# A change to a kernel

A Trainium2 kernel in raw Bass. Each change is traced through the code before it is run; then its result is given, and at the end why.

## The inputs

From the reference program:

~~~python
kernel_name = 'mk_gnn_preln_d4_gnn_r16_60fa2c'
~~~

The reference program's inputs, by name, type and shape:

~~~text
x: float32 [6250, 16]
src: int32 [206250]
dst: int32 [206250]
edge_attr_16: float32 [206250, 16]
edge_attr_8: float32 [206250, 8]
edge_type_90: int32 [206250]
L0_gnn_W1: float32 [16, 32]
L0_gnn_b1: float32 [32]
L0_gnn_W2: float32 [32, 16]
L0_gnn_b2: float32 [16]
L1_gnn_W_msg: float32 [16, 256]
L1_gnn_b_msg: float32 [256]
L1_gnn_W_attn: float32 [16, 256]
L1_gnn_b_attn: float32 [256]
L2_gnn_Ws: float32 [16, 16]
L2_gnn_Wa: float32 [1, 48]
L2_gnn_weight: float32 [30, 16, 16]
L2_gnn_w_comp: float32 [90, 30]
L3_gnn_root_w: float32 [16, 16]
L3_gnn_root_b: float32 [16]
L3_gnn_edge_w: float32 [8, 256]
L3_gnn_edge_b: float32 [256]
~~~

## The kernel

This version passes the check below. Parts that the changes do not touch are left out, as marked.

~~~python
import concourse.bass as bass
from concourse import mybir
from contextlib import ExitStack
N, E, F = 6250, 206250, 16
P = 125
C = E // P
J = N // P
R = 90
NB = 30
D8 = 8
BL = 50
NBL = C // BL
HALF = (NBL - 1) // 2
# ... lines 14 to 20 left out
CH = F * F
ROW = 3 * CH
AR = 35200
KX = 6 * F + 3
TW = F + 1
K9 = D8 + 1
PW = F * K9
BIG = 1e38
FAR = 1.0e6
EPS = 1e-5
# ... lines 31 to 48 stand in the diff
    ALU, ACT, AX = mybir.AluOpType, mybir.ActivationFunctionType, mybir.AxisListType
    X = AX.X
    ctx = ExitStack()
    with ctx:
        def sb(name, shape, dt=f32):
            return ctx.enter_context(nc.sbuf_tensor(name, shape, dt))
        def dram(name, shape, dt=f32):
            return nc.dram_tensor(name, shape, dt).ap()
        sems = {}
        def S(name):
            if name not in sems:
# ... lines 60 to 75 stand in the diff
        h = sb("h", [P, J, F])
# ... lines 77 to 80 left out
        keep = sb("keep", [P, C])
        gate_e = sb("gate_e", [P, C])
# ... lines 83 to 96 left out
        ident = sb("ident", [128, 128])
# ... lines 98 to 102 left out
        small = sb("small", [128, 1060])
# ... lines 104 to 109 left out
        srci = sb("srci", [P, C], i32)
        irel = sb("irel", [P, C], i32)
# ... lines 112 to 118 stand in the diff
        headb = sb("headb", [P, 2 * F])
        arena = sb("arena", [128, AR])
        def ar(a, n):
            return arena[0:P, a:a + n]
        SR = ar(22400, 2 * BL * 2 * F)
        EA = ar(25600, 2 * BL * F)
        def one_hots(L, ats):
            return [ar(at, NG * q * QW // 2).bitcast(bf16).rearrange("p (g c) -> p g c", g=NG)
                    for at, q in zip(ats, CHUNKS[L])]
        def codes(L, ats):
            return [arena[:, at:at + XP[L] * P // 2].bitcast(fp16) for at in ats]
# ... lines 130 to 153 stand in the diff
        XT = arena[0:KX, o:o + 3 * B1 * P // 2].bitcast(bf16).rearrange("p (s c) -> p s c", s=3); o += 3 * B1 * P // 2
        W6 = arena[0:KX, o:o + CH].bitcast(bf16); o += CH
# ... lines 156 to 173 left out
        typi = ar(o, C).bitcast(i32); o += C
# ... lines 175 to 180 left out
        lnum = ar(o, C).bitcast(i32); o += C
        work = ar(o, C).bitcast(i32); o += C
# ... lines 183 to 190 stand in the diff
        XN = ar(8000, J * 48).bitcast(bf16).rearrange("p (j k) -> p j k", k=6 * F)
        NT6 = arena[0:6 * F, 10500:10500 + J * P // 2].bitcast(bf16)
        WR6 = arena[0:6 * F, 13700:13700 + R * TW // 2].bitcast(bf16)
        WRB = arena[0:F, 14500:14500 + 3 * R * TW // 2].bitcast(bf16).rearrange("p (a c) -> p a c", a=3)
        NS = ar(20000, J * 2 * F)
        nodeT = arena[0:F, 22000:22000 + J * P]
        PS = ctx.enter_context(nc.psum_tensor("PS", [128, 4096], f32))
# ... lines 198 to 200 left out
        d_end = dram("d_end", [N, 1], i32)
        d_kr = dram("d_kr", [E, 2])
# ... lines 203 to 208 stand in the diff
        d_nn = dram("d_nn", [N, PW])
        d_run = {k: dram(f"d_run_{k}", [E, WIDTH[k]]) for k in NARROW}
# ... lines 211 to 223 left out
        def blocks(step, half, fori):
            step(0, 0, 0, True)
            step(1, 1, 0, True)
            with fori(1, half) as k:
                step(2 * k, 0, k, False)
                step(2 * k + 1, 1, k, False)
            step(2 * half, 0, half, False)
        def lagged(step, half, fori):
            step(0, 0, 0, True, None)
            step(1, 1, 0, True, (0, 0, 0, True))
            step(2, 0, 1, False, (1, 1, 0, True))
            with fori(1, half - 1) as k:
                step(2 * k + 1, 1, k, False, (2 * k, 0, k, False))
                step(2 * k + 2, 0, k + 1, False, (2 * k + 1, 1, k, False))
            step(2 * half - 1, 1, half - 1, False, (2 * half - 2, 0, half - 1, False))
            step(2 * half, 0, half, False, (2 * half - 1, 1, half - 1, False))
# ... lines 240 to 250 left out
        def _(sp):
# ... lines 252 to 285 left out
            sp.dma_start(nodes(d_end), endpos[:, :]).then_inc(S("d_end"), 16)
# ... lines 287 to 296 stand in the diff
            sp.dma_start(w3[:, 0:PW].rearrange("i (o k) -> i o k", k=K9)[:, :, D8:K9],
                         A["L3_gnn_edge_b"].rearrange("(o i) -> i o", i=F).unsqueeze(2), allow_slow_non_contiguous=True).then_inc(S("l_w3"), 16)
            sp.dma_start(w3[:, PW:PW + F], A["L3_gnn_root_w"]).then_inc(S("l_w3"), 16)
            sp.wait_ge(S("l_w3"), 16 * 10)
            for a in range(LANES):
# ... lines 302 to 315 stand in the diff
                        sp.dma_start(EA[:, s * BL * F:(s + 1) * BL * F],
                                     ea16[:, bass.ds(b * (BL * F), BL * F)]).then_inc(S(f"ea_{s}"), 16)
# ... lines 318 to 335 left out
            for part in range(3):
                sp.dma_start(W6[6 * F + part:6 * F + part + 1, :], W1B[F:F + 1, part, :]).then_inc(S("l_w6"), 16)
            sp.wait_ge(S("wrel"), 1)
            sp.dma_start(d_w.rearrange("a r o -> r a o"), small[0:R, 640:896].rearrange("r (a o) -> r a o", a=F))\
                .then_inc(S("d_w"), 16)
            sp.wait_ge(S("d_w"), 16)
            sp.dma_start(wk[:, :].rearrange("i (r c) -> i r c", c=TW)[:, :, 0:F],
                         d_w.rearrange("a r o -> (a r o)").rearrange("(r i o) -> i r o", i=F, o=F)).then_inc(S("l_wk"), 16)
            sp.wait_ge(S("h_soft"), 1)
            sp.dma_start(nodes(d_feat), flat(h)).then_inc(S("tab_soft"), 16)
            sp.wait_ge(S("x6_0"), 16 * (5 * HALF + 3))
            sp.wait_ge(S("x6_1"), 16 * (5 * HALF + 2))
            def features(b, s):
                sp.dma_start(XT[:, s, :], d_x6[:, bass.ds(b * (B1 * P), B1 * P)]).then_inc(S(f"soft_x{s}"), 16)
# ... lines 350 to 352 left out
            def put(b, s, a, t, n):
                wide_dma(sp, edges_w(d_soft[a])[:, bass.ds(b * (B1 * CH) + t * CH, n * CH)],
                         XS[:, s, a, t:t + n, :].rearrange("p t c -> p (t c)"), f"soft_s{s}")
            def store(b, s, done):
                sp.wait_ge(S("soft_sum"), (B1 - 1) * b + B1 // 2)
                put(b, s, 1, 0, B1 // 2)
                put(b, s, 2, 0, B1 // 2)
                put(b, s, 0, 0, B1)
                sp.wait_ge(S("soft_done"), done)
                put(b, s, 1, B1 // 2, B1 // 2)
                put(b, s, 2, B1 // 2, B1 // 2)
# ... lines 364 to 402 left out
        def _(gp):
# ... lines 404 to 408 left out
            gp.affine_select(out=ident[:, :], in_=ident[:, :], compare_op=ALU.not_equal, fill=1.0,
                             base=0, pattern=[[-1, 128]], channel_multiplier=1).then_inc(S("id"), 1)
# ... lines 411 to 426 left out
            gp.wait_ge(S("d_end"), 16)
            gp.wait_ge(S("l_fd"), 16)
            gather(head_pos[:, :], d_end, first_dst[:, :], "g_head")
            def narrow(L):
# ... lines 431 to 437 stand in the diff
                w = WIDTH[L]
                gp.wait_ge(S("n_r0"), upto(L, "r0", 16 * (HALF + 1)))
                gp.wait_ge(S("n_r1"), upto(L, "r1", 16 * HALF))
# ... lines 441 to 480 left out
        def _(act):
            def store_runs(L):
                w = WIDTH[L]
                run = edges_w(d_run[L])
                return lambda b, s: act.dma_start(run[:, bass.ds(b * (BL * w), BL * w)],
                                                  SR[:, s * BL * w:(s + 1) * BL * w]).then_inc(S(f"n_r{s}"), 16)
            act.wait_ge(S("l_dst"), 32)
            act.dma_start(first_dst[:, :], edges(A["dst"])[:, 0:1], allow_slow_non_contiguous=True).then_inc(S("l_fd"), 16)
# ... lines 489 to 504 stand in the diff
                if not first:
                    act.wait_ge(S("n_run"), upto("nn", "run", b - 1))
                act.activation(E9[:, s, :, 0:D8], EA[:, s * BL * D8:(s + 1) * BL * D8].rearrange("p (t k) -> p t k", k=D8),
                               ACT.Copy).then_inc(S("n_e9"), 1)
# ... lines 509 to 520 left out
            def picked(L):
                store = store_runs(L)
                x6 = L == "conv1"
# ... lines 524 to 530 stand in the diff
                            act.wait_ge(S("n_run"), upto(L, "run", b - 2))
                        put(L, last[0], last[1])
                    if last and x6:
                        for g in (1, 2, 3, 4):
                            x6_out(*last, g)
                    if last:
                        act.wait_ge(S("n_run"), upto(L, "run", last[0] + 1))
                        store(last[0], last[1])
# ... lines 539 to 545 stand in the diff
                    for g in range(5):
# ... lines 547 to 558 stand in the diff
            for n in range((J + 3) // 4):
# ... lines 560 to 594 left out
            for j in range(J):
                for n in range(2):
                    act.wait_ge(S("rel_mm"), 3 * j + n + 1)
                    if j >= 4:
                        act.wait_ge(S(f"rel_t{j % 4}"), 32 * (j // 4))
# ... lines 600 to 606 stand in the diff
                w = min(4, J - 4 * n) * P
                act.activation(nodeT[:, n * 500:n * 500 + w], PS[0:F, (n % 2) * 512:(n % 2) * 512 + w],
                               ACT.Copy).then_inc(S("t3_ev"), 1)
# ... lines 610 to 620 left out
        def _(pe):
            pe.wait_ge(S("cst"), 1)
            pe.wait_ge(S("id"), 2)
            pe.wait_ge(S("l_w"), 16 * 11)
# ... lines 625 to 642 stand in the diff
                      start=True, stop=True).then_inc(S("wrel_p"), 1)
# ... lines 644 to 673 left out
            def pick(L, b, q, start):
                c0, nq = CHUNKS[L][0], NQ[L]
                i = int(q >= c0)
                at = (q - i * c0) * QW
# ... lines 678 to 683 left out
                for n, g in enumerate((0, NG - 1, *range(1, NG - 1))):
                    w = min(LANES, J - g * LANES) * F
                    for part in range(PARTS):
                        ins = pe.matmul(PS[0:w, 2048 + (q % 3) * 512:2048 + (q % 3) * 512 + QW],
                                        TB[:, part, g * LANES * F:g * LANES * F + w], OH[L][i][:, g, at:at + QW],
# ... lines 689 to 695 stand in the diff
                    lanes = MK[L][:, q % 3, t % Q4 * P:(t % Q4 + 1) * P]
# ... lines 697 to 708 stand in the diff
                def step(b, s, k, first, last):
                    for q in range(nq):
                        pick(L, b, q, not last)
                        if q >= 2:
                            sum_lanes(L, b, q - 2, not last)
                        elif last:
# ... lines 715 to 723 stand in the diff
            pe.wait_ge(S("x6_ev"), 5 * NBL)
            carries("conv1", 0)
# ... lines 726 to 734 left out
            for j in range(J):
                at = 2048 + (j // 32) * 512 + (j % 32) * F
# ... lines 737 to 797 left out
            for j in range(J):
                for n in range(3):
# ... lines 800 to 805 left out
                    pe.matmul(PS[0:P, bank:bank + 510], NT6[:, j * P:(j + 1) * P], WR6[:, n * 510:(n + 1) * 510],
# ... lines 807 to 812 stand in the diff
            pe.wait_ge(S("t3_ev"), (J + 3) // 4)
            for n in range((J + 2) // 3):
                if n >= 2:
                    pe.wait_ge(S("nn_ev"), n - 1)
                for j in range(3 * n, min(3 * n + 3, J)):
                    at = 1024 + (n % 2) * 512 + (j % 3) * (PW + F)
# ... lines 819 to 824 left out
        def _(dve):
            v = nc.vector
            count = [0]
            def link(ins):
                count[0] += 1
                ins.then_inc(S("dve"), 1)
                dve.wait_ge(S("dve"), count[0])
            def bc(ap, n):
                return ap.unsqueeze(2).broadcast_to([ap.shape[0], ap.shape[1], n])
            def mid(ap, n):
                return ap.unsqueeze(1).broadcast_to([ap.shape[0], n, ap.shape[1]])
# ... lines 836 to 861 left out
            link(v.tensor_scalar(pnum, pnum, 16, None, ALU.logical_shift_right))
# ... lines 863 to 876 stand in the diff
            link(v.tensor_tensor(w2v, g2v, bc(ncol[:, :], SUB), ALU.is_lt))
# ... lines 878 to 904 left out
            v.tensor_copy(carryT[0:F, 0:P], small[0:F, 17:18].broadcast_to([F, P])).then_inc(S("wa"), 1)
# ... lines 906 to 916 stand in the diff
            v.tensor_copy(small[0:R, 640:640 + F * F], PS[0:R, 2560:2560 + F * F]).then_inc(S("wrel"), 1)
            v.tensor_scalar(diag[:, :], ident[0:P, 0:P], one_run[:, 0:1], None, ALU.mult).then_inc(S("diag"), 1)
# ... lines 919 to 921 left out
            def norm(name, done):
# ... lines 923 to 933 left out
                if done:
                    ins.then_inc(S(done), 1)
# ... lines 936 to 973 stand in the diff
                dve.wait_ge(S("n_tt"), upto(L, "tt", 1))
                link(v.tensor_copy(small[0:w, 920:920 + P], PS[0:w, 3072:3072 + P]))
                v.tensor_tensor_scan(carryT[0:w, 1:P + 1], runT[0:w, :], small[0:w, 920:920 + P], 0.0,
                                     ALU.mult, ALU.add).then_inc(S("n_cs"), 1)
                dve.wait_ge(S("n_cb"), upto(L, "cb", 1))
                dve.wait_ge(S("n_hg"), upto(L, "hg", 16))
                v.tensor_tensor(headb[:, 0:w], headb[:, 0:w], PS[0:P, 3584:3584 + w], ALU.add).then_inc(S("n_merged"), 1)
                dve.wait_ge(S("n_ns"), upto(L, "ns", 16 * J))
                ns = NS[:, 0:J * w].rearrange("p (j c) -> p j c", j=J)
                link(v.tensor_tensor(ns, ns, bc(has[:, :], w), ALU.mult))
                return ns
            def split_edges(b, s, k, first):
# ... lines 986 to 988 left out
                own = S("n_dve")
# ... lines 990 to 1004 left out
                own_link(v.tensor_tensor(r1, a, mid(gv, BL), ALU.mult))
# ... lines 1006 to 1016 stand in the diff
                    for c in range(lo, hi):
                        ins = v.tensor_scalar(OH[L][i][:, c, :], PI[L][s][0:P, at:at + n], lane[0:P, c:c + 1], None, ALU.is_equal)
                    if hi == NG:
                        ins.then_inc(S("n_oh"), 1)
                def mask(b, s, q, start):
                    dve.wait_ge(S("n_acc"), upto(L, "acc", nq * b + q + 1))
                    if q >= 3:
                        dve.wait_ge(S("n_sum"), upto(L, "sum", nq * b + q - 2))
                    elif not start:
                        dve.wait_ge(S("n_sum"), upto(L, "sum", nq * (b - 1) + nq - 2 + (q - nq) % 3))
                    v.scalar_tensor_tensor(MK[L][:, q % 3, :], LI[L][s][:, q * QW:(q + 1) * QW], lane[:, NG:NG + 1],
                                           PS[:, 2048 + (q % 3) * 512:2048 + (q % 3) * 512 + QW],
# ... lines 1029 to 1035 stand in the diff
                            dve.wait_ge(S("n_run"), upto(L, "run", b))
# ... lines 1037 to 1047 stand in the diff
                        dve.wait_ge(S("n_e9"), b + 1)
                    dve.wait_ge(S("n_sum"), upto(L, "sum", nq * b + (TRI * u + TRI - 1) // Q4 + 1))
                    at = (u % 4) * 512
                    v.tensor_tensor(TM[:, u * TRI * PW:(u + 1) * TRI * PW].rearrange("p (t o k) -> p t o k", t=TRI, k=K9),
                                    PS[0:P, at:at + TRI * PW].rearrange("p (t o k) -> p t o k", t=TRI, k=K9),
                                    E9[:, s, NP[L] + u * TRI:NP[L] + (u + 1) * TRI, :].unsqueeze(2).broadcast_to([P, TRI, F, K9]),
# ... lines 1054 to 1068 stand in the diff
                    if L == "nn" and last:
# ... lines 1070 to 1096 left out
                    if L == "conv1":
# ... lines 1098 to 1103 stand in the diff
                link(v.tensor_copy(TB[:, 0, :], h0))
                link(v.tensor_tensor(t1, h0, TB[:, 0, :], ALU.subtract))
                link(v.tensor_copy(TB[:, 1, :], t1))
# ... lines 1107 to 1118 stand in the diff
            norm("ln1", None)
            v.tensor_tensor(h[:, :, :], h[:, :, :], bc(dinv[:, :], F), ALU.mult).then_inc(S("h_conv1"), 1)
            dve.wait_ge(S("h_conv1"), 1)
            dve.wait_ge(S("d_kr"), 32)
            ns = picked("conv1")
# ... lines 1124 to 1131 left out
            ns = picked("conv2")
# ... lines 1133 to 1227 left out
            for part, m in ((HG, 0), (CB, 1)):
                two = part[:, CH:ROW].rearrange("p (a c) -> p a c", a=2)
                link(v.tensor_tensor(two, two, mid(HM[:, m, :], 2), ALU.mult))
            link(v.tensor_tensor(HG[:, CH:ROW], HG[:, CH:ROW], CB[:, CH:ROW], ALU.add))
            v.tensor_copy(HG[:, 0:CH], HM[:, 2, :]).then_inc(S("soft_merged"), 1)
            dve.wait_ge(S("l_wk"), 16)
            for n in range(3):
                v.tensor_copy(WRB[:, n, :], wk[:, :]).then_inc(S("wk_parts"), 1)
                dve.wait_ge(S("wk_parts"), n + 1)
                if n < 2:
# ... lines 1238 to 1260 left out
            for j in range(J):
# ... lines 1262 to 1264 left out
                bank = 1024 + ((3 * j + 2) % 6) * 512
# ... lines 1266 to 1272 stand in the diff
            dve.wait_ge(S("rel_nodes"), 1)
# ... lines 1274 to 1278 left out
            ns = picked("nn")
# ... lines 1280 to 1296 left out
~~~

## The check

Each version is built for the chip and then run in the instruction-level simulator with its race detector on. The run must end, and the outputs must be finite and agree with the reference within bounds. A version can fail by a data race, a semaphore race, a deadlock, NaN or inf, wrong values, a read of memory that it has not written, or a refusal by the build. The simulator fills memory that was never written with NaN and refuses most reads of bytes that still belong to an earlier tile.

## Change 1, to the kernel above

~~~diff
--- before.py
+++ after.py
@@ -31,18 +31,21 @@
 NARROW = ("conv1", "conv2", "rel", "nn")
 WIDTH = {"conv1": F, "conv2": F, "rel": 2 * F, "nn": F}
 GROW = {"conv1": F, "conv2": F, "rel": TW, "nn": PW}
-PICKED = ("conv1", "conv2", "nn")
+PICKED = NARROW
 ROOTS = ("deg", "ln1", "ln2", "ln3", "ln4")
 PARTS = 3
 LANES = 8
 NG = (J + LANES - 1) // LANES
 Q4 = 4
-CHUNKS = {"conv1": (3, 3), "conv2": (4, 3), "nn": (3, 3)}
+CHUNKS = {"conv1": (3, 3), "conv2": (4, 3), "rel": (3, 3), "nn": (3, 3)}
 NQ = {L: sum(c) for L, c in CHUNKS.items()}
 XP = {L: Q4 * n for L, n in NQ.items()}
 NP = {L: BL - n for L, n in XP.items()}
 TRI = 3
 NTRI = XP["nn"] // TRI
+NPAIR = XP["rel"] // 2
+HC = XP["rel"] // 2
+PUTS = {"conv1": 1, "conv2": 1, "rel": 2, "nn": 0}
 QW = Q4 * P
 def graph_layers(nc, A, out):
     f32, i32, bf16, fp16 = mybir.dt.float32, mybir.dt.int32, mybir.dt.bfloat16, mybir.dt.float16
@@ -60,16 +63,16 @@
                 sems[name] = ctx.enter_context(nc.semaphore(name))
             return sems[name]
         def pooled(L):
-            return NP[L] if L in PICKED else BL
+            return NP[L]
         def total(L, key):
-            pe = int(L in PICKED)
-            nq = NQ[L] if pe else 0
+            nq = NQ[L]
+            codes = 48 if L == "rel" else 32
             return {"g0": 16 * pooled(L) * (HALF + 1), "g1": 16 * pooled(L) * HALF,
                     "r0": 16 * (HALF + 1), "r1": 16 * HALF, "run": NBL, "hg": 16, "hs": 16,
                     "ns": 16 * J, "merged": 1, "tt": 1, "cs": 1, "cb": 1,
-                    "code0": 32 * (HALF + 1) * pe, "code1": 32 * HALF * pe, "tb": pe,
-                    "oh": 2 * NBL * pe, "acc": nq * NBL, "mk": nq * NBL,
-                    "sum": nq * NBL, "put": NBL * pe}[key]
+                    "code0": codes * (HALF + 1), "code1": codes * HALF, "tb": 1,
+                    "oh": 2 * NBL, "acc": nq * NBL, "mk": nq * NBL,
+                    "sum": nq * NBL, "put": PUTS[L] * NBL}[key]
         def upto(L, key, value):
             return value + sum(total(M, key) for M in NARROW[:NARROW.index(L)])
         x = sb("x", [P, J, F])
@@ -112,7 +115,9 @@
         TB = sb("TB", [P, PARTS, J * F], bf16)
         lane = sb("lane", [128, NG + 1])
         lanei = sb("lanei", [128, 2], i32)
-        fold = sb("fold", [128, F])
+        fold = sb("fold", [128, TW])
+        foldt = sb("foldt", [F, 128])
+        wt = sb("wt", [R, PARTS, CH], bf16)
         foldw = sb("foldw", [128, PW])
         w3 = sb("w3", [F, PW + F])
         carryT = sb("carryT", [128, 128])
@@ -130,24 +135,31 @@
         def masks(at):
             return arena[:, at:at + 3 * QW].rearrange("p (s c) -> p s c", s=3)
         GC = ar(0, 2 * BL * F).rearrange("p (s t w) -> p s t w", s=2, t=BL)
-        GR = ar(0, 2 * BL * TW).rearrange("p (s t w) -> p s t w", s=2, t=BL)
+        GR = ar(0, 2 * NP["rel"] * TW).rearrange("p (s t w) -> p s t w", s=2, t=NP["rel"])
+        HW = ar(900, BL * TW).rearrange("p (t w) -> p t w", t=BL)
+        HS = ar(1760, 2 * XP["rel"] * TW).rearrange("p (s t w) -> p s t w", s=2, t=XP["rel"])
+        TR2 = ar(4940, HC * CH)
+        OT = [arena[0:R, at:at + HC * P // 2].bitcast(bf16) for at in (8012, 8762)]
+        TI = [arena[:, at:at + XP["rel"] * P // 2].bitcast(fp16) for at in (30100, 31600)]
         GN = ar(0, 2 * NP["nn"] * PW).rearrange("p (s t w) -> p s t w", s=2, t=NP["nn"])
         GB = {"conv1": GC, "conv2": GC, "rel": GR, "nn": GN}
         X6 = ar(3200, BL * 50).bitcast(bf16).rearrange("p (c k) -> p c k", k=100)
         X6T = arena[0:KX, 6000:6000 + 2 * B1 * P // 2].bitcast(bf16).rearrange("p (s c) -> p s c", s=2)
         r1 = ar(14400, BL * F).rearrange("p (c f) -> p c f", f=F)
         r2 = ar(15200, BL * F).rearrange("p (c f) -> p c f", f=F)
-        V = ar(14400, BL * 2 * F)
+        V = ar(2580, BL * TW)
+        MR = V[:, 0:BL * F].rearrange("p (t c) -> p t c", t=BL)
+        SC2 = V[:, BL * F:BL * TW]
         TM = ar(8988, XP["nn"] * PW)
         MN = ar(12444, BL * F).rearrange("p (t c) -> p t c", t=BL)
         E9 = ar(13244, 2 * BL * K9).rearrange("p (s t k) -> p s t k", s=2, k=K9)
         OH = {"conv1": one_hots("conv1", (7250, 16000)), "conv2": one_hots("conv2", (7250, 16000)),
-              "nn": one_hots("nn", (14144, 27200))}
+              "rel": one_hots("rel", (9520, 14770)), "nn": one_hots("nn", (14144, 27200))}
         PI = {"conv1": codes("conv1", (27200, 28950)), "conv2": codes("conv2", (27200, 28950)),
-              "nn": codes("nn", (19394, 20894))}
+              "rel": codes("rel", (20020, 25600)), "nn": codes("nn", (19394, 20894))}
         LI = {"conv1": codes("conv1", (30700, 32450)), "conv2": codes("conv2", (30700, 32450)),
-              "nn": codes("nn", (24000, 32450))}
-        MK = {"conv1": masks(1600), "conv2": masks(1600), "nn": masks(7488)}
+              "rel": codes("rel", (27100, 28600)), "nn": codes("nn", (24000, 32450))}
+        MK = {"conv1": masks(1600), "conv2": masks(1600), "rel": masks(3440), "nn": masks(7488)}
         o = 0
         XS = ar(o, 3 * B1 * ROW).rearrange("p (s a t c) -> p s a t c", s=3, a=3, t=B1); o += 3 * B1 * ROW
         GH = ar(o, 3 * B1 * F).rearrange("p (s t f) -> p s t f", s=3, t=B1); o += 3 * B1 * F
@@ -183,8 +195,9 @@
         pval = pnum.bitcast(f32)
         lval = lnum.bitcast(f32)
         CQ = 15
-        codeT = arena[0:C // CQ, o:o + CQ * P].bitcast(fp16).rearrange("q (a c) -> q a c", a=2); o += CQ * P
-        assert o <= 25600, o
+        tval = work.bitcast(f32)
+        codeT = arena[0:C // CQ, o:o + 2 * CQ * P].bitcast(fp16).rearrange("q (a c) -> q a c", a=4); o += 2 * CQ * P
+        assert o <= AR, o
         TR = arena[0:P, 0:4 * R * TW].rearrange("p (s c) -> p s c", s=4)
         TP = arena[0:P, 0:J * (PW + F)].rearrange("p (j c) -> p j c", j=J)
         HT32 = arena[0:2 * F, 0:J * P]
@@ -203,6 +216,7 @@
         d_x6 = dram("d_x6", [KX, C * P], bf16)
         d_pick = dram("d_pick", [C * P], fp16)
         d_lane = dram("d_lane", [C * P], fp16)
+        d_type = dram("d_type", [C * P], fp16)
         d_w = dram("d_w", [F, R, F])
         d_soft = [dram(f"d_soft_{a}", [E, CH]) for a in ("max", "den", "num")]
         d_rel = dram("d_rel", [N * R, TW])
@@ -287,10 +301,10 @@
             sp.wait_ge(S("h_conv1"), 1)
             sp.dma_start(nodes(d_h), flat(h)).then_inc(S("tab_conv1"), 16)
             sp.wait_ge(S("d_kr"), 32)
-            sp.wait_ge(S("code_t"), 8)
-            for a, to in enumerate((d_pick, d_lane)):
+            sp.wait_ge(S("code_t"), 12)
+            for a, to in enumerate((d_pick, d_lane, d_type)):
                 sp.dma_start(to.rearrange("(q c) -> q c", c=CQ * P), codeT[:, a, :]).then_inc(S("d_code"), 16)
-            sp.wait_ge(S("d_code"), 32)
+            sp.wait_ge(S("d_code"), 48)
             for k in range(D8):
                 sp.dma_start(w3[:, 0:PW].rearrange("i (o k) -> i o k", k=K9)[:, :, k:k + 1],
                              A["L3_gnn_edge_w"][k, :].rearrange("(o i) -> i o", i=F).unsqueeze(2), allow_slow_non_contiguous=True).then_inc(S("l_w3"), 16)
@@ -302,14 +316,17 @@
                 sp.dma_start(foldw[a * F:(a + 1) * F, :], w3[:, 0:PW]).then_inc(S("l_w3"), 16)
             def narrow(L):
                 def step(b, s, k, first):
-                    if L in PICKED:
+                    if not first:
+                        sp.wait_ge(S("n_mk"), upto(L, "mk", NQ[L] * (b - 1)))
+                    at, n = b * (BL * P) + NP[L] * P, XP[L] * P
+                    if L == "rel":
                         if not first:
-                            sp.wait_ge(S("n_mk"), upto(L, "mk", NQ[L] * (b - 1)))
-                        at, n = b * (BL * P) + NP[L] * P, XP[L] * P
-                        sp.dma_start(PI[L][s], d_pick[bass.ds(at, n)].partition_broadcast(128))\
-                            .then_inc(S(f"n_code{s}"), 16)
-                        sp.dma_start(LI[L][s], d_lane[bass.ds(at, n)].partition_broadcast(128))\
-                            .then_inc(S(f"n_code{s}"), 16)
+                            sp.wait_ge(S("n_ot"), 2 * (b - 1))
+                        sp.dma_start(TI[s], d_type[bass.ds(at, n)].partition_broadcast(128)).then_inc(S(f"n_code{s}"), 16)
+                    sp.dma_start(PI[L][s], d_pick[bass.ds(at, n)].partition_broadcast(128))\
+                        .then_inc(S(f"n_code{s}"), 16)
+                    sp.dma_start(LI[L][s], d_lane[bass.ds(at, n)].partition_broadcast(128))\
+                        .then_inc(S(f"n_code{s}"), 16)
                     if L == "conv1":
                         if not first:
                             sp.wait_ge(S("split"), b - 1)
@@ -431,7 +448,9 @@
                 g = GB[L]
                 for b in range(NBL):
                     s = b % 2
-                    if b >= 2:
+                    if b >= 2 and L == "rel":
+                        gp.wait_ge(S("n_gc"), b - 1)
+                    elif b >= 2:
                         gp.wait_ge(S("n_run"), upto(L, "run", b - 1))
                     for t in range(pooled(L)):
                         gather(g[:, s, t, :], d_tab[L], index[L][:, b * BL + t:b * BL + t + 1], f"n_g{s}")
@@ -489,16 +508,29 @@
             def root(name):
                 act.wait_ge(S("root_var"), ROOTS.index(name) + 1)
                 act.activation(st2[:, :], st1[:, :], ACT.Sqrt).then_inc(S("root_std"), 1)
-            for n in range(8):
+            for n in range(12):
                 act.wait_ge(S("code_p"), n // 4 + 1)
                 w = min(4, CQ - 4 * (n % 4)) * P
-                act.activation(codeT[:, n // 4, (n % 4) * QW:(n % 4) * QW + w], PS[0:C // CQ, n * 512:n * 512 + w], ACT.Copy)\
+                at = n % 8 * 512
+                act.activation(codeT[:, n // 4, (n % 4) * QW:(n % 4) * QW + w], PS[0:C // CQ, at:at + w], ACT.Copy)\
                     .then_inc(S("code_t"), 1)
             root("deg")
             root("ln1")
             def put(L, b, s):
                 act.wait_ge(S("n_sum"), upto(L, "sum", NQ[L] * (b + 1)))
                 act.activation(GC[:, s, NP[L]:BL, :], PS[0:P, 3584:3584 + XP[L] * F].rearrange("p (t f) -> p t f", f=F),
+                               ACT.Copy).then_inc(S("n_put"), 1)
+            def pooled_rows(b, s, k, first):
+                act.wait_ge(S(f"n_g{s}"), upto("rel", f"g{s}", 16 * NP["rel"] * (k + 1)))
+                if not (first and s == 0):
+                    act.wait_ge(S("n_run"), upto("rel", "run", b))
+                act.activation(HW[:, 0:NP["rel"], :], GR[:, s], ACT.Copy).then_inc(S("n_gc"), 1)
+            def put_half(b, s, first, c):
+                act.wait_ge(S("n_sum"), upto("rel", "sum", NQ["rel"] * b + CHUNKS["rel"][0] * (c + 1)))
+                if not first:
+                    act.wait_ge(S("n_run"), upto("rel", "run", b - 1))
+                act.activation(HS[:, s, c * HC:(c + 1) * HC, :],
+                               PS[0:P, 3584 + c * HC * TW:3584 + (c + 1) * HC * TW].rearrange("p (t f) -> p t f", f=TW),
                                ACT.Copy).then_inc(S("n_put"), 1)
             def edge_rows(b, s, k, first):
                 act.wait_ge(S(f"ea_{s}"), 16 * (HALF + 1 - s) + 16 * (k + 1))
@@ -524,7 +556,12 @@
                 def step(b, s, k, first, last):
                     if last and x6:
                         x6_out(*last, 0)
-                    if L == "nn":
+                    if L == "rel" and last:
+                        pooled_rows(*last)
+                        put_half(last[0], last[1], last[3], 1)
+                    if L == "rel":
+                        put_half(b, s, first, 0)
+                    elif L == "nn":
                         edge_rows(b, s, k, first)
                     elif last:
                         if not last[3]:
@@ -539,7 +576,10 @@
                 if L == "nn":
                     act.wait_ge(S("n_tb"), upto(L, "tb", 1))
                 lagged(step, HALF, act.Fori)
-                if L != "nn":
+                if L == "rel":
+                    pooled_rows(NBL - 1, 0, HALF, False)
+                    put_half(NBL - 1, 0, False, 1)
+                elif L != "nn":
                     act.wait_ge(S("n_run"), upto(L, "run", NBL - 2))
                     put(L, NBL - 1, 0)
                 if x6:
@@ -547,12 +587,6 @@
                         x6_out(NBL - 1, 0, HALF, False, g)
                 act.wait_ge(S("n_run"), upto(L, "run", NBL))
                 store(NBL - 1, 0)
-            def narrow(L):
-                store = store_runs(L)
-                def step(b, s, k, first):
-                    act.wait_ge(S("n_run"), upto(L, "run", b + 1))
-                    store(b, s)
-                blocks(step, HALF, act.Fori)
             picked("conv1")
             act.wait_ge(S("x6_0"), 16 * (5 * HALF + 3))
             act.wait_ge(S("x6_1"), 16 * (5 * HALF + 2))
@@ -600,7 +634,7 @@
                     bank = 1024 + ((3 * j + n) % 6) * 512
                     act.activation(TR[:, j % 4, n * 510:(n + 1) * 510], PS[0:P, bank:bank + 510], ACT.Copy)\
                         .then_inc(S("rel_act"), 1)
-            narrow("rel")
+            picked("rel")
             root("ln4")
             for n in range((J + 3) // 4):
                 act.wait_ge(S("t3"), n + 1)
@@ -625,18 +659,21 @@
             pe.wait_ge(S("bnd"), 1)
             pe.matmul(PS[0:P, 0:P], ones[0:1, 0:P], small[0:1, 400:400 + P], start=True, stop=True).then_inc(S("bnd_b"), 1)
             pe.wait_ge(S("code"), 1)
-            for n, t in enumerate((pval, lval)):
+            for n, t in enumerate((pval, lval, tval)):
                 cols = t.rearrange("p (q c) -> p c q", c=CQ)
+                if n == 2:
+                    pe.wait_ge(S("code_t"), 4)
                 for c in range(CQ):
-                    at = n * 2048 + (c // 4) * 512 + (c % 4) * P
+                    at = n % 2 * 2048 + (c // 4) * 512 + (c % 4) * P
                     ins = pe.transpose(PS[0:C // CQ, at:at + P], cols[:, c, :], ident[0:P, 0:P])
                 ins.then_inc(S("code_p"), 1)
-            pe.wait_ge(S("code_t"), 8)
+            pe.wait_ge(S("code_t"), 12)
             pe.wait_ge(S("wa"), 1)
             pe.matmul(PS[0:F, 512:515], small[0:F, 0:F], small[0:F, 16:19], start=True, stop=True)
             pe.matmul(PS[0:P, 1024:1024 + F], carryT[0:F, 0:P], small[0:F, 0:F], start=True, stop=True).then_inc(S("gate_v"), 1)
             pe.wait_ge(S("wa"), 2)
-            pe.matmul(PS[0:P, 1536:1536 + F], carryT[0:F, 0:P], small[0:F, 0:F], start=True, stop=True).then_inc(S("gate_v"), 1)
+            pe.matmul(PS[0:P, 1536:1536 + F], carryT[0:F, 0:P], small[0:F, 0:F], start=True, stop=True)
+            pe.matmul(PS[:, 3584:3585], foldt[:, :], small[0:F, 20:21], start=True, stop=True).then_inc(S("gate_v"), 1)
             pe.transpose(PS[0:NB, 2048:2048 + R], small[0:R, 32:32 + NB], ident[0:R, 0:R]).then_inc(S("wct"), 1)
             pe.wait_ge(S("wct_c"), 1)
             pe.matmul(PS[0:R, 2560:2560 + F * F], small[0:NB, 480:480 + R], small[0:NB, 64:64 + F * F],
@@ -689,7 +726,9 @@
                                         start=n == 0 and part == 0, stop=n == NG - 1 and part == PARTS - 1)
                 ins.then_inc(S("n_acc"), 1)
             def sum_lanes(L, b, q, start):
-                if L != "nn" and q == 0 and not start:
+                if L == "rel" and (q == CHUNKS[L][0] or q == 0 and not start):
+                    pe.wait_ge(S("n_put"), upto(L, "put", 2 * b + q // CHUNKS[L][0]))
+                elif L != "nn" and q == 0 and not start:
                     pe.wait_ge(S("n_put"), upto(L, "put", b))
                 pe.wait_ge(S("n_mk"), upto(L, "mk", NQ[L] * b + q + 1))
                 for t in range(q * Q4, q * Q4 + Q4):
@@ -697,12 +736,26 @@
                     if L == "nn":
                         u = t // TRI
                         if t % TRI == 0 and (u >= 4 or not start):
-                            pe.wait_ge(S("n_pr"), NTRI * b + u - 3)
+                            pe.wait_ge(S("n_pr"), NPAIR * NBL + NTRI * b + u - 3)
                         at = (u % 4) * 512 + (t % TRI) * PW
                         ins = pe.matmul(PS[0:P, at:at + PW], lanes, foldw[:, :], start=True, stop=True)
                     else:
-                        ins = pe.matmul(PS[0:P, 3584 + t * F:3584 + (t + 1) * F], lanes, fold[:, :], start=True, stop=True)
+                        w = GROW[L]
+                        ins = pe.matmul(PS[0:P, 3584 + t * w:3584 + (t + 1) * w], lanes, fold[:, 0:w], start=True, stop=True)
                 ins.then_inc(S("n_sum"), 1)
+            def type_weights(b, j, start):
+                c = int(j >= CHUNKS["rel"][0])
+                if j == c * CHUNKS["rel"][0]:
+                    pe.wait_ge(S("n_ot"), 2 * b + c + 1)
+                for u in (2 * j, 2 * j + 1):
+                    if u >= 4 or not start:
+                        pe.wait_ge(S("n_pr"), NPAIR * b + u - 3)
+                    for t in (2 * u, 2 * u + 1):
+                        at = (u % 4) * 512 + t % 2 * CH
+                        for part in range(PARTS):
+                            ins = pe.matmul(PS[0:P, at:at + CH], OT[c][:, (t - c * HC) * P:(t - c * HC + 1) * P], wt[:, part, :],
+                                            start=part == 0, stop=part == PARTS - 1)
+                    ins.then_inc(S("n_w"), 1)
             def picked(L):
                 pe.wait_ge(S("n_tb"), upto(L, "tb", 1))
                 nq = NQ[L]
@@ -715,9 +768,16 @@
                             sum_lanes(L, last[0], nq - 2 + q, last[0] == 0 if isinstance(last[0], int) else False)
                         if L == "conv1" and last and q < 5:
                             split_tr(*last, q)
+                        if L == "rel" and q >= 4:
+                            type_weights(b, q - 4, not last)
+                        elif L == "rel" and last:
+                            type_weights(last[0], q + 2, last[3] and last[1] == 0)
                 lagged(step, HALF, pe.Fori)
                 for q in (nq - 2, nq - 1):
                     sum_lanes(L, NBL - 1, q, False)
+                if L == "rel":
+                    for j in (2, 3, 4, 5):
+                        type_weights(NBL - 1, j, False)
             picked("conv1")
             for g in range(5):
                 split_tr(NBL - 1, 0, HALF, False, g)
@@ -807,6 +867,7 @@
                               start=True, stop=True).then_inc(S("rel_mm"), 1)
             pe.wait_ge(S("rel_act"), 2 * J)
             pe.wait_ge(S("rel_evd"), J)
+            picked("rel")
             carries("rel", 0)
             node_transposes("t3", "h_nn")
             pe.wait_ge(S("l_w3"), 16 * 18)
@@ -863,14 +924,15 @@
             link(v.scalar_tensor_tensor(lnum, pnum, -float(J), srci[:, :], ALU.mult, ALU.add))
             link(v.tensor_scalar(work, lnum, 3, None, ALU.logical_shift_right))
             v.scalar_tensor_tensor(pval, work, 128.0, pnum, ALU.mult, ALU.add)
-            v.scalar_tensor_tensor(lval, work, -float(LANES), lnum, ALU.mult, ALU.add).then_inc(S("code"), 1)
+            link(v.scalar_tensor_tensor(lval, work, -float(LANES), lnum, ALU.mult, ALU.add))
+            v.tensor_copy(tval, typi).then_inc(S("code"), 1)
             dve.wait_ge(S("iota"), 3)
             link(v.tensor_scalar(lanei[:, 1:2], lanei[:, 0:1], 4, None, ALU.logical_shift_right))
             link(v.tensor_copy(lane[:, 0:1], lanei[:, 0:1]))
             for g in range(1, NG):
                 v.tensor_scalar(lane[:, g:g + 1], lane[:, 0:1], 128.0 * g, None, ALU.add)
             v.tensor_copy(lane[:, NG:NG + 1], lanei[:, 1:2])
-            link(v.tensor_reduce(fold[:, :], ident[:, :].rearrange("p (a f) -> p f a", f=F), X, ALU.add))
+            link(v.tensor_reduce(fold[:, 0:F], ident[:, :].rearrange("p (a f) -> p f a", f=F), X, ALU.add))
             dve.wait_ge(S("g_sub"), 16 * J)
             g2v = g2.rearrange("p (j q) -> p j q", j=J)
             w2v = wide[:, 0:J * SUB].rearrange("p (j q) -> p j q", j=J)
@@ -906,11 +968,14 @@
             dve.wait_ge(S("gate_v"), 1)
             gv = small[0:P, 900:900 + F]
             link(v.tensor_copy(gv, PS[0:P, 1024:1024 + F]))
+            v.tensor_copy(small[0:F, 20:21], PS[0:F, 512:513])
+            v.tensor_copy(foldt[:, :].rearrange("f (a b) -> f a b", a=LANES), mid(ident[0:F, 0:F], LANES))
             link(v.tensor_copy(wk[:, :].rearrange("i (r c) -> i r c", c=TW)[:, :, F],
                                PS[0:F, 512:513].broadcast_to([F, R])))
             v.tensor_copy(carryT[0:F, 0:P], small[0:F, 18:19].broadcast_to([F, P])).then_inc(S("wa"), 1)
             dve.wait_ge(S("gate_v"), 2)
             link(v.tensor_copy(gdst[:, :], PS[0:P, 1536:1536 + F]))
+            link(v.tensor_copy(fold[:, F:TW], PS[:, 3584:3585]))
             dve.wait_ge(S("wct"), 1)
             v.tensor_copy(small[0:NB, 480:480 + R], PS[0:NB, 2048:2048 + R]).then_inc(S("wct_c"), 1)
             dve.wait_ge(S("wrel_p"), 1)
@@ -936,38 +1001,6 @@
                     dve.wait_ge(S(done), 1)
                 else:
                     link(ins)
-            def narrow(L):
-                w = WIDTH[L]
-                g = GB[L]
-                r = SR[:, 0:2 * BL * w].rearrange("p (s t c) -> p s t c", s=2, t=BL)
-                m = V[:, 0:BL * F].rearrange("p (t c) -> p t c", t=BL)
-                sc = V[:, BL * F:BL * F + BL]
-                own = S("n_dve")
-                base = 8 * NBL
-                def step(b, s, k, first):
-                    dve.wait_ge(S(f"n_g{s}"), upto(L, f"g{s}", 16 * BL * (k + 1)))
-                    if not first or b > 0:
-                        dve.wait_ge(S("n_run"), upto(L, "run", b))
-                    if not first:
-                        dve.wait_ge(S(f"n_r{s}"), upto(L, f"r{s}", 16 * k))
-                    if L == "rel":
-                        v.tensor_tensor(sc, g[:, s, :, F], gate_e[:, bass.ds(b * BL, BL)], ALU.add).then_inc(own, 1)
-                        dve.wait_ge(own, base + 2 * b + 1)
-                        v.tensor_tensor(m, g[:, s, :, 0:F], bc(sc, F), ALU.mult).then_inc(own, 1)
-                        dve.wait_ge(own, base + 2 * b + 2)
-                    kb = keep[:, bass.ds(b * BL, BL)]
-                    for f in range(w):
-                        if L == "rel" and f >= F:
-                            data = g[:, s, :, f - F]
-                        else:
-                            data = m[:, :, f]
-                        zero_start = first and s == 0
-                        ins = v.tensor_tensor_scan(r[:, s, :, f], kb, data,
-                                                   0.0 if zero_start else r[:, 1 - s, BL - 1:BL, f], ALU.mult, ALU.add)
-                    ins.then_inc(S("n_run"), 1)
-                    dve.wait_ge(S("n_run"), upto(L, "run", b + 1))
-                blocks(step, HALF, dve.Fori)
-                return node_rows(L)
             def node_rows(L):
                 w = WIDTH[L]
                 link(v.memset(carryT[:, 0:1], 0.0))
@@ -1006,11 +1039,12 @@
                 v.tensor_reduce(gate_e[:, bass.ds(b * BL, BL)], r1, X, ALU.add).then_inc(S("split"), 1)
                 dve.wait_ge(S("split"), b + 1)
             def picked(L):
-                r = SR[:, 0:2 * BL * F].rearrange("p (s t c) -> p s t c", s=2, t=BL)
+                w = WIDTH[L]
+                r = SR[:, 0:2 * BL * w].rearrange("p (s t c) -> p s t c", s=2, t=BL)
                 nq = NQ[L]
                 def one_hot(b, s, k, i, lo, hi):
                     if lo == 0 and i == 0:
-                        dve.wait_ge(S(f"n_code{s}"), upto(L, f"code{s}", 32 * (k + 1)))
+                        dve.wait_ge(S(f"n_code{s}"), upto(L, f"code{s}", (48 if L == "rel" else 32) * (k + 1)))
                     if lo == 0 and (not isinstance(b, int) or b > 0):
                         dve.wait_ge(S("n_acc"), upto(L, "acc", nq * (b - 1) + sum(CHUNKS[L][:i + 1])))
                     at, n = sum(CHUNKS[L][:i]) * QW, CHUNKS[L][i] * QW
@@ -1029,7 +1063,7 @@
                                            ALU.is_equal, ALU.mult).then_inc(S("n_mk"), 1)
                 def scans(b, s, k, first, lo, hi):
                     if lo == 0:
-                        if L != "nn":
+                        if L in ("conv1", "conv2"):
                             dve.wait_ge(S(f"n_g{s}"), upto(L, f"g{s}", 16 * NP[L] * (k + 1)))
                             dve.wait_ge(S("n_put"), upto(L, "put", b + 1))
                         if not first or s == 1:
@@ -1037,11 +1071,16 @@
                         if not first:
                             dve.wait_ge(S(f"n_r{s}"), upto(L, f"r{s}", 16 * k))
                     for f in range(lo, hi):
-                        ins = v.tensor_tensor_scan(r[:, s, :, f], keep[:, bass.ds(b * BL, BL)],
-                                                   MN[:, :, f] if L == "nn" else GC[:, s, :, f],
+                        if L == "nn":
+                            data = MN[:, :, f]
+                        elif L == "rel":
+                            data = MR[:, :, f] if f < F else HW[:, :, f - F]
+                        else:
+                            data = GC[:, s, :, f]
+                        ins = v.tensor_tensor_scan(r[:, s, :, f], keep[:, bass.ds(b * BL, BL)], data,
                                                    0.0 if first and s == 0 else r[:, 1 - s, BL - 1:BL, f],
                                                    ALU.mult, ALU.add)
-                    if hi == F:
+                    if hi == w:
                         ins.then_inc(S("n_run"), 1)
                 def product(b, s, u):
                     if u == 0:
@@ -1054,15 +1093,78 @@
                                     ALU.mult).then_inc(S("n_pr"), 1)
                 def messages(b, s, k):
                     n, own = NP[L], S("n_dve")
-                    dve.wait_ge(S("n_pr"), NTRI * (b + 1))
+                    dve.wait_ge(S("n_pr"), NPAIR * NBL + NTRI * (b + 1))
                     v.tensor_reduce(MN[:, n:BL, :], TM.rearrange("p (t o k) -> p t o k", o=F, k=K9), X, ALU.add)
                     dve.wait_ge(S(f"n_g{s}"), upto(L, f"g{s}", 16 * n * (k + 1)))
                     rows = GN[:, s].rearrange("p t (o k) -> p t o k", k=K9)
                     v.tensor_tensor(rows, rows, E9[:, s, 0:n, :].unsqueeze(2).broadcast_to([P, n, F, K9]),
                                     ALU.mult).then_inc(own, 1)
-                    dve.wait_ge(own, 10 * NBL + 2 * b + 1)
+                    dve.wait_ge(own, 12 * NBL + 2 * b + 1)
                     v.tensor_reduce(MN[:, 0:n, :], rows, X, ALU.add).then_inc(own, 1)
-                    dve.wait_ge(own, 10 * NBL + 2 * b + 2)
+                    dve.wait_ge(own, 12 * NBL + 2 * b + 2)
+                def type_hot(b, s, c):
+                    if c or not isinstance(b, int) or b > 0:
+                        dve.wait_ge(S("n_w"), NPAIR * (b - 1) + NPAIR // 2 * (c + 1)) if not isinstance(b, int) or b > 0 else None
+                    v.tensor_scalar(OT[c][:, :], TI[s][0:R, c * HC * P:(c + 1) * HC * P], lane[0:R, 0:1], None, ALU.is_equal)\
+                        .then_inc(S("n_ot"), 1)
+                def relate(b, s, j):
+                    c = int(j >= CHUNKS["rel"][0])
+                    if j == c * CHUNKS["rel"][0]:
+                        dve.wait_ge(S("n_put"), upto(L, "put", 2 * b + c + 1))
+                    for u in (2 * j, 2 * j + 1):
+                        dve.wait_ge(S("n_w"), NPAIR * b + u + 1)
+                        at = (u % 4) * 512
+                        to = (2 * u - c * HC) * CH
+                        v.tensor_tensor(TR2[:, to:to + 2 * CH].rearrange("p (t o i) -> p t o i", t=2, i=F),
+                                        PS[0:P, at:at + 2 * CH].rearrange("p (t o i) -> p t o i", t=2, i=F),
+                                        HS[:, s, 2 * u:2 * u + 2, 0:F].unsqueeze(2).broadcast_to([P, 2, F, F]),
+                                        ALU.mult).then_inc(S("n_pr"), 1)
+                def fold_inputs(b, c):
+                    dve.wait_ge(S("n_pr"), NPAIR * b + NPAIR // 2 * (c + 1))
+                    at = NP["rel"] + c * HC
+                    v.tensor_reduce(HW[:, at:at + HC, 0:F], TR2.rearrange("p (t o i) -> p t o i", o=F, i=F), X, ALU.add)\
+                        .then_inc(S("n_dve"), 1)
+                def gate(b, s):
+                    n, own = NP["rel"], S("n_dve")
+                    dve.wait_ge(S("n_gc"), b + 1)
+                    v.tensor_tensor(SC2[:, 0:n], HW[:, 0:n, F], gate_e[:, bass.ds(b * BL, n)], ALU.add)
+                    v.tensor_tensor(SC2[:, n:BL], HS[:, s, :, F], gate_e[:, bass.ds(b * BL + n, BL - n)], ALU.add).then_inc(own, 1)
+                    dve.wait_ge(own, 8 * NBL + 4 * b + 3)
+                    v.tensor_tensor(MR, HW[:, :, 0:F], bc(SC2, F), ALU.mult).then_inc(own, 1)
+                    dve.wait_ge(own, 8 * NBL + 4 * b + 4)
+                def step_rel(b, s, k, first, last):
+                    final = isinstance(b, int) and b == NBL - 1
+                    mask(b, s, 0, not last)
+                    if last:
+                        type_hot(last[0], last[1], 1)
+                        relate(last[0], last[1], 1)
+                    one_hot(b, s, k, 1, 0, 4)
+                    mask(b, s, 1, not last)
+                    if last:
+                        relate(last[0], last[1], 2)
+                        fold_inputs(last[0], 0)
+                    one_hot(b, s, k, 1, 4, NG)
+                    mask(b, s, 2, not last)
+                    type_hot(b, s, 0)
+                    if last:
+                        relate(last[0], last[1], 3)
+                    if not final:
+                        one_hot(b + 1, 1 - s, k + s, 0, 0, 4)
+                    mask(b, s, 3, not last)
+                    if last:
+                        relate(last[0], last[1], 4)
+                    if not final:
+                        one_hot(b + 1, 1 - s, k + s, 0, 4, NG)
+                    mask(b, s, 4, not last)
+                    if last:
+                        relate(last[0], last[1], 5)
+                        fold_inputs(last[0], 1)
+                        gate(last[0], last[1])
+                        scans(*last, 0, 12)
+                    mask(b, s, 5, not last)
+                    relate(b, s, 0)
+                    if last:
+                        scans(*last, 12, w)
                 def step(b, s, k, first, last):
                     final = isinstance(b, int) and b == NBL - 1
                     mask(b, s, 0, not last)
@@ -1098,6 +1200,14 @@
                         split_edges(b, s, k, first)
                 if L == "nn":
                     link(v.memset(E9, 1.0))
+                if L == "rel":
+                    rest = TR2[0:R, 0:CH]
+                    link(v.tensor_copy(rest.rearrange("r (o i) -> r o i", i=F),
+                                       small[0:R, 640:640 + CH].rearrange("r (i o) -> r o i", o=F)))
+                    for part in range(PARTS):
+                        link(v.tensor_copy(wt[:, part, :], rest))
+                        if part < PARTS - 1:
+                            link(v.tensor_tensor(rest, rest, wt[:, part, :], ALU.subtract))
                 h0 = h[:, :, :].rearrange("p j f -> p (j f)")
                 t1 = tmp[:, :, :].rearrange("p j f -> p (j f)")
                 t2 = tmp2[:, :, :].rearrange("p j f -> p (j f)")
@@ -1107,12 +1217,21 @@
                 link(v.tensor_tensor(t2, t1, TB[:, 1, :], ALU.subtract))
                 v.tensor_copy(TB[:, 2, :], t2).then_inc(S("n_tb"), 1)
                 one_hot(0, 0, 0, 0, 0, NG)
-                lagged(step, HALF, dve.Fori)
+                lagged(step_rel if L == "rel" else step, HALF, dve.Fori)
+                if L == "rel":
+                    type_hot(NBL - 1, 0, 1)
+                    relate(NBL - 1, 0, 1)
+                    relate(NBL - 1, 0, 2)
+                    fold_inputs(NBL - 1, 0)
+                    for j in (3, 4, 5):
+                        relate(NBL - 1, 0, j)
+                    fold_inputs(NBL - 1, 1)
+                    gate(NBL - 1, 0)
                 if L == "nn":
                     for u in range(4, NTRI):
                         product(NBL - 1, 0, u)
                     messages(NBL - 1, 0, HALF)
-                scans(NBL - 1, 0, HALF, False, 0, F)
+                scans(NBL - 1, 0, HALF, False, 0, w)
                 dve.wait_ge(S("n_run"), upto(L, "run", NBL))
                 return node_rows(L)
             dve.wait_ge(S("l_x"), 16)
@@ -1266,7 +1385,7 @@
                 v.tensor_copy(TR[:, j % 4, 1020:1530], PS[0:P, bank:bank + 510]).then_inc(S("rel_evd"), 1)
             for s in range(4):
                 dve.wait_ge(S(f"rel_t{s}"), 32 * ((J - s + 3) // 4))
-            ns = narrow("rel")
+            ns = picked("rel")
             link(v.tensor_tensor(tmp[:, :, :], ns[:, :, F:2 * F], bc(qf[:, :], F), ALU.mult))
             link(v.tensor_tensor(tmp[:, :, :], tmp[:, :, :], ns[:, :, 0:F], ALU.add))
             v.tensor_tensor(x[:, :, :], x[:, :, :], tmp[:, :, :], ALU.add).then_inc(S("rel_nodes"), 1)
~~~

### Trace

1. The hunks in order.
- Constants: `PICKED = NARROW`, `CHUNKS["rel"] = (3, 3)`, hence NQ 6, XP 24, NP 26; `NPAIR` 12, `HC` 12, `PUTS`.
- `total`: 48 code increments per rel block, two puts per rel block.
- SBUF: `fold` gains a column; `foldt` and `wt` are new.
- Arena: `GR`, `HW`, `HS`, `V`, `TR2`, `OT`, `TI` and the rel `OH`/`PI`/`LI`/`MK`; `codeT` gets four planes and the assert moves to `AR`.
- DRAM: `d_type`. SP stores three code planes and loads `TI`.
- GpSimd: rel slots wait on `n_gc`. ACT: `pooled_rows`, `put_half`, 12 code evacuations, `picked("rel")`.
- PE: `tval` transposes, a gate column in bank 7, `type_weights` in banks 0 to 3, `n_pr` offset by 396.
- DVE: `tval`, `foldt`, `fold[:, F:TW]`, `wt` fill, `type_hot`, `relate`, `fold_inputs`, `gate`, `step_rel`; the old `narrow` goes.

2. Arena during rel: GR 0 to 884, HW 900 to 1750, HS 1760 to 2576, V 2580 to 3430, MK 3440 to 4940, TR2 4940 to 8012, OT 8012 to 9512, OH 9520 to 20020, PI 20020 to 21520, SR 22400 to 25600, second PI to 27100, LI to 30100, TI to 33100. AR is 35200. The live buffers are disjoint. NS (20000 to 21600) lies over OH and PI, but it is needed only after the runs.

3. Code planes. `codeT` holds 110 rows of 4 x 1875 fp16, and plane 2 fills one row of `d_type` per q. For n = 2 the transposes write banks 0 to 3 after `pe.wait_ge(S("code_t"), 4)`, when those banks are evacuated. ACT trips 8 to 11 use `at = n % 8 * 512`, the same banks, after `code_p` 3. The final 12 is reached. `work` is overwritten by `tval` only after `link` on its last reader. Whether `codeT` meets another live buffer above 25600 depends on left-out offsets; SP's own EA and code loads come after `d_code` 48.

4. Gate column. `foldt[f, a*16+b]` is the identity at (f, b), so the [128, 1] product is v[p % 16]. `small[0:F, 20:21]` and `foldt` are written before the second `wa`, which PE awaits; `gate_v` 2 sits on the new matmul and DVE awaits it before `fold[:, F:TW]`. The gathered rows hold h·v in column F too, because `wk[..., F]` is the same v for every r. The gate agrees.

5. Could bank 7 collide? PE writes t = 12 onward while ACT could read columns 0 to 203 of the same bank; the Trainium skill's PSUM page makes that an error even for disjoint columns. At q = 3 PE waits for `n_put` 2b+1, and at q = 0 for 2b. `put_half` waits for sums 6b+3 and 6b+6. The width is 24 x 17 = 408, inside 512.

6. Weight banks. Each u uses 2 x 256 columns, one full bank. Three parts accumulate before the second t's `start`, so clearing the bank's bits harms no open group. At b = 1, u = 0, PE needs `n_pr` 9, which is block 0's u = 8 product. Right reuse distance. Picks use banks 4 to 6.

7. Does block b cycle? DVE mask 0 precedes `type_hot(last, 1)`, which needs `n_w` 12(b-1), finished in PE's previous step. PE q = 0 runs j = 2 with products 1 and 2 of the last block, made by `relate(b, 0)` earlier. PE q = 1 runs j = 3, needing `n_ot` 2b and products up to 4, given by `relate(last, 1)` after mask 0. PE q = 4 needs u = 8 and 9 products, after mask 3; q = 5 needs u = 10 and 11, after mask 4 and before mask 5. ACT's `put_half(b, s, first, 0)` needs sum 6b+3 from PE q = 4, and `relate(b, 0)` follows. No cycle. The last block's tail mirrors this with j = 2 to 5.

8. Counters. `n_dve` in rel: fold 1, fold 2, gate 3 and 4 per block on base 8·NBL; nn starts at 12·NBL. `n_ot` is 2 per block, and SP's 2(b-1) covers block b-2's second `type_hot`. At b = 0, c = 1 the conditional yields no wait, and OT[1] is fresh. HW: ACT waits for `n_run` b before its 26 rows; DVE fills rows 26 to 49 itself. ACT's 26 rows are closed by its wait. SP's call of `narrow("rel")` is in left-out lines and no change to it is visible; nothing is concluded from that.

9. Operand legality: OT is [90, 1500] bf16 and `wt` [90, 256] bf16 per part, both starting at partition 0. `relate` has only one PSUM input. Each new operand fits its engine.

10. Is `wt` the same weight the table uses? The passing path writes
`sp.dma_start(d_w.rearrange("a r o -> r a o"), small[0:R, 640:896].rearrange("r (a o) -> r a o", a=F))`,
so `d_w[a, r, o] = small[r, 640 + 16a + o]`. It is read back as
`d_w.rearrange("a r o -> (a r o)").rearrange("(r i o) -> i r o", i=F, o=F)`.
That is a reinterpretation, not a transpose. Relation r', input i is flat row m = 16r' + i, which is a = m // 90, r = m % 90. For r' = 1, i = 0: m = 16, so a = 0, r = 16, giving `small[16, 640 + o]`.

11. The new fill is `small[0:R, 640:640 + CH].rearrange("r (i o) -> r o i", o=F)` into `rest`, then the three parts of `wt`. For r = 1, i = 0 it takes `small[1, 640 + o]`. Only m with m // 90 = i and m % 90 = r' agree, such as r' = 0, i = 0. Could something rewrite `small` 640 to 895 with the reinterpreted form? The printed writer is the PSUM copy with `wrel`, and the printed readback goes to `wk`. No changed line reloads it.

12. Effect: `type_hot` selects row r of `wt`, `relate` multiplies by h and `fold_inputs` sums over i. So 24 of every 50 edge columns get messages from another matrix, while the 26 gathered ones use `d_rel` built from `wk`. The passing version took all 50 from `wk`, so that is the layout the reference wants. Splitting in three parts keeps precision and does not mend the indexing. Everything stays finite, and the result feeds `x`.

13. Weighing: the handshakes and banks traced close, with residual doubt over left-out arena offsets and SP's rel call. The wrong relation matrix is certain on every schedule and touches nearly half of the edges. The forecast is finite outputs outside the bounds.

Verdict before the run: it gives wrong values (chance of passing: 5 in 100).

### Result

The version failed with a data race.

~~~text
RaceCondition: Single-core race (core 0)
WRITE(arena) without proper synchronization with prior op READ(arena) which is DVE instruction #10151, but this WRITE is only synchronized with DVE instructions through #10150.
Prior Instruction I-28371 : DVE TensorReduce wait:S[n_pr]>=6 out=[dt.float32@arena_set+1342:[[35200, 125], [17, 12], [1, 16]]] in=[dt.float32@arena_set+4940:[[35200, 125], [16, 192], [1, 16]]] op=AluOpType.add axis=AxisListType.X  update:S[n_dve]++1
Current Instruction I-28382 : DVE TensorTensor wait:S[n_w]>=7 out=[dt.float32@arena_set+4940:[[35200, 125], [1, 512]]] in=[dt.float32@PS_set+1024:[[4096, 125], [1, 512]], dt.float32@arena_set+1964:[[35200, 125], [17, 2], [0, 16], [1, 16]]] op=AluOpType.mult  update:S[n_pr]++1
~~~

## Trying a fix

The prior READ is `fold_inputs(0, 0)`: it waits for `n_pr` 6 and reads `TR2` from arena column 4940. The current WRITE is `relate(0, 0, 3)` at u = 6, waiting for `n_w` 7; `to` is (12 - 12) * 256 = 0, the same columns. The last observed DVE work is product 5; PE's `n_w` says nothing of the reduce. The change's one-buffer `TR2` lacks this wait. The reduce raises `n_dve` to 8·NBL + 4b + c + 1, so waiting inside `fold_inputs` covers loop and tail. Second fault, hidden by the race: steps 10 to 12 show `wt` filled without the `d_w` reinterpretation. Reloading `small` 640 to 895 from `d_w` after its store supplies that layout; `d_w` 32 lets DVE await it.

~~~diff
--- before.py
+++ after.py
@@ -357,4 +357,6 @@
                 .then_inc(S("d_w"), 16)
             sp.wait_ge(S("d_w"), 16)
+            sp.dma_start(small[0:R, 640:640 + CH],
+                         d_w.rearrange("a r o -> (a r o)").rearrange("(r c) -> r c", c=CH)).then_inc(S("d_w"), 16)
             sp.dma_start(wk[:, :].rearrange("i (r c) -> i r c", c=TW)[:, :, 0:F],
                          d_w.rearrange("a r o -> (a r o)").rearrange("(r i o) -> i r o", i=F, o=F)).then_inc(S("l_wk"), 16)
@@ -1125,4 +1127,5 @@
                     v.tensor_reduce(HW[:, at:at + HC, 0:F], TR2.rearrange("p (t o i) -> p t o i", o=F, i=F), X, ALU.add)\
                         .then_inc(S("n_dve"), 1)
+                    dve.wait_ge(S("n_dve"), 8 * NBL + 4 * b + c + 1)
                 def gate(b, s):
                     n, own = NP["rel"], S("n_dve")
@@ -1202,4 +1205,5 @@
                     link(v.memset(E9, 1.0))
                 if L == "rel":
+                    dve.wait_ge(S("d_w"), 32)
                     rest = TR2[0:R, 0:CH]
                     link(v.tensor_copy(rest.rearrange("r (o i) -> r o i", i=F),
~~~

Each reduce is now awaited before its half of `TR2` is rewritten; its count, 4b + 1 or 4b + 2 above 8·NBL, comes before gate's 4b + 3. The reload follows the store from `small`, and its increment follows SP's wait for 16, so that wait stays exact. DVE reads row r' as flat r'·256 + 16i + o, as `wk` does. The risk is a left-out user of `small` 640 to 895, which is unlikely, or a later race. Passing is likelier than not. Chance of passing: 77 in 100.

The patched version passed the check.

The run confirms that the patched version, not run on a chip, passes the check. The new wait orders the fold before u = 6 and so cures the race. After c = 1 `TR2` needs no more than gate's wait for `4 * b + 3`; after c = 0 the new wait also holds, in the loop, the one-hot, mask and `type_hot` work before u = 6, which does not need the fold. "its half of `TR2`" is wrong: each reduce reads all of it.

## Why change 1 failed

The rule comes from the message: a DVE write over bytes that an earlier DVE instruction reads must be ordered by a wait that covers that reader, through its own increment or that of a later DVE instruction, or by an explicit drain between the two. Before the change, `m` was rewritten only after the wait on `n_run` for the previous block. The second fault's rule: two paths to one sum must index the weights alike.

On a chip the reported pair is likely harmless: the Trainium skill's PSUM page calls VectorE's queue strict FIFO, and other DVE instructions stand between. In the last block's tail the fold and the product are adjacent in the DVE code. Its VectorE page measures only read-after-write, so that case is not settled.

The trace in hindsight. Step 2 found the arena buffers disjoint and went no further; `TR2` reusing its own bytes within a block was never tested. Step 7 followed `n_w`, `n_pr` and `n_ot` for cycles only. Step 8 counted "fold 1, fold 2, gate 3 and 4" without asking who waits for count 1. Comparing `to` at u = 0 and u = 6, then looking between `fold_inputs(last[0], 0)` and `relate(last[0], last[1], 3)` for a wait that covers the fold, on its `n_dve` count or on a later DVE increment, would have shown the race.

Steps 10 to 12 named a second fault, the layout of `small`. The failing run stopped at the race, so wrong values were not seen. The patched version mends that layout too and passes, which agrees with the finding, but no run had the race cured and the old layout kept. Step 13's "the handshakes and banks traced close" missed the race, and its forecast of finite outputs outside the bounds was not what the run reported.

To carry over. When a scratch buffer is refilled, as here for each half of a block, take the refill's first write and find the wait or explicit drain that covers the completion of the last reader of the old contents, even when both run on DVE.
